# A change to a kernel

A Trainium2 kernel in raw Bass. Each change is traced through the code before it is run; then its result is given, and at the end why.

## The inputs

From the reference program:

~~~python
kernel_name = 'mk_xattn_seq_d2_seqx_r4_15ef7e'
~~~

The reference program's inputs, by name, type and shape:

~~~text
x: float32 [2, 512, 512]
ctx_2048: float32 [2, 1024, 512]
mask_Bx1xSxS2_ff0: float32 [2, 1, 512, 1024]
L0_xattn_Wq: float32 [512, 512]
L0_xattn_bq: float32 [512]
L0_xattn_Wk: float32 [512, 128]
L0_xattn_bk: float32 [128]
L0_xattn_Wv: float32 [512, 128]
L0_xattn_bv: float32 [128]
L0_xattn_Wo: float32 [512, 512]
L0_xattn_bo: float32 [512]
L0_xattn_gamma: float32 [512]
L0_xattn_beta: float32 [512]
L1_xattn_ln1_scale: float32 [512]
L1_xattn_ln1_offset: float32 [512]
L1_xattn_wq1: float32 [512, 2048]
L1_xattn_bq1: float32 [2048]
L1_xattn_wk1: float32 [512, 2048]
L1_xattn_bk1: float32 [2048]
L1_xattn_wv1: float32 [512, 2048]
L1_xattn_bv1: float32 [2048]
L1_xattn_wo1: float32 [2048, 512]
L1_xattn_bo1: float32 [512]
L1_xattn_bias_k1: float32 [1, 1, 16, 128]
L1_xattn_bias_v1: float32 [1, 1, 16, 128]
L1_xattn_ln2_scale: float32 [512]
L1_xattn_ln2_offset: float32 [512]
L1_xattn_wq2: float32 [512, 2048]
L1_xattn_bq2: float32 [2048]
L1_xattn_wk2: float32 [512, 2048]
L1_xattn_bk2: float32 [2048]
L1_xattn_wv2: float32 [512, 2048]
L1_xattn_bv2: float32 [2048]
L1_xattn_wo2: float32 [2048, 512]
L1_xattn_bo2: float32 [512]
L1_xattn_bias_k2: float32 [1, 1, 16, 128]
L1_xattn_bias_v2: float32 [1, 1, 16, 128]
L1_xattn_ln_mlp_scale: float32 [512]
L1_xattn_ln_mlp_offset: float32 [512]
L1_xattn_w_fc1: float32 [512, 2048]
L1_xattn_b_fc1: float32 [2048]
L1_xattn_w_fc2: float32 [2048, 512]
L1_xattn_b_fc2: float32 [512]
~~~

## The kernel

This version passes the check below. Parts that the changes do not touch are left out, as marked.

~~~python
from contextlib import ExitStack
import numpy as np
import concourse.bass as bass
from concourse import mybir
F32 = mybir.dt.float32
F32R = mybir.dt.float32r
BF16 = mybir.dt.bfloat16
F16 = mybir.dt.float16
ALU = mybir.AluOpType
ACT = mybir.ActivationFunctionType
AX = mybir.AxisListType
P = 128
B, L, S, D = 2, 512, 1024, 512
# ... lines 14 to 62 left out
def build(nc, d):
    with ExitStack() as ctx:
# ... lines 65 to 88 left out
        ident = sb("ident", [P, P], F32)
# ... lines 90 to 140 left out
        wo = sb("wo", [P, 2, D], F32R, 2)
        proj = sb("proj", [P, 512], F32, 2)
        cT = [nc.alloc_sbuf_tensor_at(f"cT{i}", [P, L], F32R, offset=at[0] - (2 - i) * 2048) for i in range(2)]
        projected_at = at[0]
        kT = [sb(f"kT{h}_", [P, S], F32R, 2) for h in range(2)]
        qT = [sb(f"qT{h}_", [P, L], F32R, 2) for h in range(2)]
# ... lines 147 to 165 left out
        gT = [[sb(f"gT{k}{i}_", [P, L], F32R, 2) for i in range(2)] for k in range(2)]
# ... lines 167 to 169 left out
        w2 = (wo_even, wo)
        assert max(ends) <= nc.sbuf_usable_end, (max(ends), nc.sbuf_usable_end)
        ps_s = [ctx.enter_context(nc.psum_tensor(f"ps_s{i}", [P, S], F32)) for i in range(2)]
        ps_t = [ctx.enter_context(nc.psum_tensor(f"ps_t{i}", [P, 512], F32)) for i in range(2)]
        ps_m = [ctx.enter_context(nc.psum_tensor(f"ps_m{i}", [P, 512], F32)) for i in range(2)]
        ring1 = [*ps_t, *ps_m]
# ... lines 176 to 193 left out
        m_filled, m_free = sem("m_filled"), sem("m_free")
# ... lines 195 to 212 left out
        px_done, c_hi = sem("px_done"), sem("c_hi")
# ... lines 214 to 237 left out
        turn_banks = [*ps_t, ps_m[1]]
# ... lines 239 to 252 left out
        def turned_bank(c):
            return ps_s[c // 2][:, c % 2 * 512:(c % 2 + 1) * 512]
        @block.sync
        def _(sp):
# ... lines 257 to 261 left out
            def load_wob(b, f):
# ... lines 263 to 265 left out
                sp.dma_start(wob[f % 2][:], d["wo"][f, :, :, :]).then_inc(wob_in[f % 2], 16)
# ... lines 267 to 286 left out
            def batch(b, last):
# ... lines 288 to 322 left out
                def load_wo(f):
                    load_vo(b * VO_B + 2 * f + 1, d["wo"][f, :, :, :])
# ... lines 325 to 362 left out
                load_vo(b * VO_B + 2 * V_B, d["wo"][V_B, :, :, :])
                for fp in range(1, FPAIRS):
                    load_vo(b * VO_B + 2 * V_B + fp, d["wo"][V_B + fp, :, :, :])
# ... lines 366 to 398 left out
        def _(pool):
# ... lines 400 to 402 left out
            nc.gpsimd.memset(ident[:], 0.0).then_inc(const_made, 1)
            pool.wait_ge(const_made, 1)
            nc.gpsimd.affine_select(out=ident[:], in_=ident[:], compare_op=ALU.not_equal, fill=1.0, base=0,
# ... lines 406 to 421 left out
            def lo_o(use, w=wo):
# ... lines 423 to 572 left out
        def _(act):
# ... lines 574 to 586 left out
            def split_o(use, w=wo):
# ... lines 588 to 617 left out
            def batch(b, last):
# ... lines 619 to 658 left out
                for y in range(LAYERS):
                    act.wait_ge(row1_filled, LAYERS * b + y + 1)
                    copy(rows1[y][:], ps_t[y][:]).then_inc(row1_made, 1)
                for y in range(LAYERS):
# ... lines 663 to 689 left out
                    def hi_c(n):
                        act.wait_ge(proj_lo, V0 + V_PAIR + 2)
                        act.wait_ge(m_filled, rt + n + 1)
                        copy(cT[0][:], bank1(n)[:]).then_inc(c_hi, 1)
# ... lines 694 to 801 left out
                    turned(n + (L_T0 if more else E_T0), 4)
                    exp(6)
                    turned(n + (L_T1 if more else E_T1), 5)
                    exp(7)
                    extra_weights(1)
                    if more:
                        split_v(b * VO_B + 2 * f + 2)
                    turned(n + (L_T2 if more else E_T2), 6)
                    turned(n + (L_T3 if more else E_T3), 7)
                    if more:
                        hi_column(n + L_K0[0], 1, 0, k_half(0, 0))
                    hi_c(n + (L_PV1 if more else E_PV1))
                    if more:
                        hi_column(n + L_K0[1], 1, 0, k_half(0, 1))
                root(b * ROWS + 3)
                turn_hi(b * 3 + 2)
                split_o(b * VO_B + 2 * V_B, w2[0])
                def gelu(fp):
                    act.wait_ge(g_lo, (b * FPAIRS + fp) * 2 + 2)
                    for i in range(2):
                        act.wait_ge(bank_filled, b * U_B + U_B - U_MLP + 2 * fp + i + 1)
                        nc.scalar.activation(g[i][:], ps_m[i][:], ACT.Gelu,
                                             bias=colf[:, fp * 2 + i:fp * 2 + i + 1]).then_inc(bank_free, 1)
                    for i in range(2):
                        act.wait_ge(bank_free, b * U_B + U_B - U_MLP + 2 * fp + i + 3)
                        copy(gT[fp % 2][i][0][:], g[i][:]).then_inc(g_hi, 1)
                gelu(0)
                split_o(b * VO_B + 2 * V_B + 1, w2[1])
                for fp in range(1, FPAIRS):
                    more = fp % 2 == 1 and fp < FPAIRS - 1
                    if more:
                        split_qk(b * QK_B + 2 + V_B + fp // 2, 0)
                    gelu(fp)
                    if fp + 1 < FPAIRS:
                        act.wait_ge(mlp_out, b * FPAIRS + fp + 2)
                        split_o(b * VO_B + 2 * V_B + fp + 1, w2[(fp + 1) % 2])
                    if more:
                        split_qk(b * QK_B + 2 + V_B + fp // 2, 1)
                    if fp == 5 and not last:
                        hi_kv(b + 1)
                        hi_ctx(b + 1, 0)
                        hi_ctx(b + 1, 1)
                    if fp == 6 and not last:
                        hi_ctx(b + 1, 2)
                        hi_ctx(b + 1, 3)
                if not last:
                    hi_x(b + 1)
            for b in range(B):
                batch(b, b == B - 1)
        @block.tensor
        def _(pe):
            def passes(out, lhs, rhs, n_tiles, start=True, stop=True):
                for c in range(n_tiles):
                    for i, (x, y) in enumerate(PASSES):
                        mm = nc.tensor.matmul(out, lhs(x, c), rhs(y, c), start=start and c == 0 and i == 0,
                                              stop=stop and c == n_tiles - 1 and i == 2)
                return mm
            def normed(outs, ws, k):
                for i, c in enumerate(TURN_ORDER):
                    pe.wait_ge(h_hi, CT * k + i + 1)
                    for out, w in zip(outs, ws):
                        for x in range(2):
                            nc.tensor.matmul(out, w(x, c), hT[0][:, c, :], start=i == 0 and x == 0, stop=False)
                pe.wait_ge(h_lo, CT * (k + 1))
                last = []
                for out, w in zip(outs, ws):
                    for i, c in enumerate(TURN_ORDER):
                        mm = nc.tensor.matmul(out, w(0, c), hT[1][:, c, :], start=False, stop=i == CT - 1)
                    last.append(mm)
                return last
            def free(n):
                pe.wait_ge(bank_free, n + 1)
            def turn(k, src, ready=None):
                for lt in range(LT):
                    if ready is not None:
                        pe.wait_ge(ln_done, ready + lt + 1)
                    for c in TURN_ORDER:
                        mm = nc.tensor.transpose(turned_bank(c)[:, lt * P:(lt + 1) * P],
                                                 src[:, lt, c * P:(c + 1) * P], ident[:])
                        if lt == LT - 1:
# ... lines 882 to 887 stand in the diff
                nb = b * U_B
                pe.wait_ge(kv_lo, b + 1)
                for i in range(2):
                    free(nb + i)
                def add_k(i, c, x, y, start=False, stop=False):
                    return nc.tensor.matmul(ps_m[i][:], w0kv[x][:, c, 0:P], ctxT[y][:, c, i * 512:(i + 1) * 512],
                                            start=start, stop=stop)
                for c in range(CT):
                    pe.wait_ge(in_hi, b * (CT + 2) + 1 + c + 1)
                    for i in range(2):
                        add_k(i, c, 0, 0, start=c == 0)
                        add_k(i, c, 1, 0)
                for c in range(CT):
                    if c < CT - 1:
                        pe.wait_ge(ctx_lo, b * (CT - 1) + c + 1)
                    else:
                        pe.wait_ge(x_lo, 2 * b + 1)
                    for i in range(2):
                        mm = add_k(i, c, 0, 1, stop=c == CT - 1)
                        if c == CT - 1:
                            mm.then_inc(bank_filled, 1)
                def project_q0(i):
                    free(nb + P_Q[i])
                    passes(ps_m[P_Q[i] % 2][:], lambda x, c: w0q[x][:, c, i * P:(i + 1) * P],
                           lambda y, c: hT[y][:, c, :], CT).then_inc(bank_filled, 1)
                def project_v0(i):
                    if i >= 2:
                        pe.wait_ge(v32_even, 4 * b + i - 1)
                        pe.wait_ge(v32_done, b * 5 + i)
                    for s in range(2):
                        st = 2 * i + s
                        mm = passes(ps_t[i % 2][:, s * 256:(s + 1) * 256],
                                    lambda x, c: ctxT[x][:, c, st * P:(st + 1) * P],
                                    lambda y, c: w0kv[y][:, c, :], CT)
                    mm.then_inc(v0_filled, 1)
                for i in range(2):
                    project_v0(i)
                pe.wait_ge(x_lo, 2 * b + 2)
                pe.wait_ge(w0q_lo, CT * b + 1)
                project_q0(0)
                for i in range(2, 4):
                    project_v0(i)
                for i in range(1, 4):
                    pe.wait_ge(w0q_lo, CT * b + i + 1)
                    project_q0(i)
                pe.wait_ge(stack_in, 16 * 18 * (b + 1))
                pe.wait_ge(v32_even, 4 * (b + 1))
                pe.wait_ge(v32_done, b * 5 + 5)
                apart()
                t0, u0, g0 = b * STEPS0, b * UNITS0, b * (STEPS0 // GROUPS)
                def place(t):
                    kp, lt = divmod(t // UNIT, LT)
                    return 2 * kp + t % UNIT // GROUPS, lt, t % GROUPS
                def scores0(t):
                    kv, lt, gr = place(t)
                    if t >= 2:
                        pe.wait_ge(max0_done, t0 + t - 1)
                    for n in range(2):
                        mm = nc.tensor.matmul(ps_s[t % 2][:, n * 512:(n + 1) * 512],
                                              q_stack[:, kv * GROUPS + gr, lt * P:(lt + 1) * P],
                                              k_stack[:, kv, n * 512:(n + 1) * 512],
                                              start=True, stop=True)
                    mm.then_inc(s0_filled, 1)
                def turned0(t):
                    pe.wait_ge(exp0_done, t0 + t + 1)
                    for q in range(2):
                        before = half_before(t, q)
                        if before is not None:
                            pe.wait_ge(t0_copied[before[1]], t0 + before[0] + 1)
                        elif bank_of_half[2 * t + q] == 2:
                            pe.wait_ge(bank_free, nb + U_PROJ0 + 2)
                        for s in range(4):
                            st = 4 * q + s
                            mm = nc.tensor.transpose(half0(t, q)[:, s * P:(s + 1) * P],
                                                     p0[t % 2][:, st * P:(st + 1) * P], ident[:])
                        mm.then_inc(t0_filled[q], 1)
                def values0(t, i):
                    kv, lt, _ = place(t)
                    u, e = t // UNIT, t % UNIT // GROUPS
                    if e == 0 and i == 0 and u >= 1:
# ... lines 968 to 978 left out
                    if i == 3 and e == 1:
                        pe.wait_ge(r0_done, u0 + u + 1)
                        nc.tensor.transpose(inverse0(u), r0[u % 2][:].rearrange("p h d -> p (h d)"),
                                            ident[:]).then_inc(rb0_filled, 1)
# ... lines 983 to 998 left out
                for y in range(LAYERS):
                    nc.tensor.matmul(ps_t[y][:], ones[:], acc[:, y, :], start=True, stop=True)\
# ... lines 1001 to 1010 left out
                for y in range(LAYERS):
# ... lines 1012 to 1042 left out
                    def turned(n, t):
                        pe.wait_ge(exp_done, T + t + 1)
                        for q in range(2):
                            free1(n + q)
                            for s in range(4):
                                st = 4 * q + s
                                mm = nc.tensor.transpose(bank1(n + q)[:, s * P:(s + 1) * P],
                                                         p[t % 2][:, st * P:(st + 1) * P], ident[:])
# ... lines 1051 to 1066 left out
                    def output(ns, h, of, lts):
                        freed(of)
                        for n, lt in zip(ns, lts):
                            free1(n)
                            passes(bank1(n)[:], lambda x, c: cT[x][:, lt * P:(lt + 1) * P],
                                   lambda q, c: wo[q][:, h, :], 1).then_inc(m_filled, 1)
# ... lines 1073 to 1103 left out
                    turned(s0 + S_T[0], 0)
                    scores(2)
                    turned(s0 + S_T[1], 1)
                    scores(3)
                    project_v(s0 + S_V3, 3)
                    turned(s0 + S_T[2], 2)
                    turned(s0 + S_T[3], 3)
                    freed(s0 + S_Q1)
                    scores(4)
                    scores(5)
                    def body(pr, first):
                        nonlocal T, V0, rt
                        f, x = f0 + pr, x0 + 2 * pr
                        it = b * V_B + f
                        T, V0, rt = it * STEPS, it * V_PAIR, b * M_B + pr * M_PAIR
                        n = M_LOOP[y]
                        if first:
                            freed(s0 + S_T[3] + 1)
                            values(n + PV0, 0)
                        else:
                            freed(n - M_PAIR + K1[1])
                            scores(4)
                            project_v(n + V2, 2)
                            scores(5)
                            project_v(n + V3, 3)
                        scores(6)
                        scores(7)
                        if not first:
                            values(n + PV0, 0, x - 1)
                        pe.wait_ge(qk_lo, 2 * (b * QK_B + 2 + f) + 3)
                        project_q(n + Q0, 0)
                        pe.wait_ge(qk_lo, 2 * (b * QK_B + 2 + f) + 4)
                        project_k(n + K0[0], 0, 0)
                        project_k(n + K0[1], 0, 1)
                        pe.wait_ge(vo_lo, b * VO_B + 2 * f + 3)
                        output([n + o for o in OUT0], 0, n + PV0, range(LT))
                        freed(n + K0[1])
                        scores(8)
                        project_q(n + Q1, 1)
                        scores(9)
                        project_k(n + K1[0], 1, 0)
                        scores(10)
                        scores(11)
                        values(n + PV1, 1, x)
                        project_k(n + K1[1], 1, 1)
                        output([n + o for o in OUT1], 1, n + PV1, range(LT))
                        pe.wait_ge(vo_lo, b * VO_B + 2 * f + 4)
                        project_v(n + V[0], 0)
                        project_v(n + V[1], 1)
                    body(0, True)
                    with pe.Fori(1, PAIRS - 1) as pr:
                        body(pr, False)
                    f, x = f0 + PAIRS - 1, x0 + X_LAYER
                    it = b * V_B + f
                    T, V0, rt = it * STEPS, it * V_PAIR, b * M_B
                    n = M_TAIL[y]
                    more = y + 1 < LAYERS
                    out0, out1 = ([n + o for o in (L_OUT0 if more else E_OUT0)],
                                  [n + o for o in (L_OUT1 if more else E_OUT1)])
                    freed(n - M_PAIR + K1[1])
                    scores(4)
                    project_v(n + L_V2, 2)
                    scores(5)
                    project_v(n + L_V3, 3)
                    scores(6)
                    scores(7)
                    values(n + (L_PV0 if more else E_PV0), 0, x - 1)
                    turned(n + (L_T0 if more else E_T0), 4)
                    turned(n + (L_T1 if more else E_T1), 5)
                    pe.wait_ge(vo_lo, b * VO_B + 2 * f + 3)
                    lts = LT if more else LT - 1
                    output(out0[:lts], 0, n + (L_PV0 if more else E_PV0), range(lts))
                    turned(n + (L_T2 if more else E_T2), 6)
                    turned(n + (L_T3 if more else E_T3), 7)
                    if more:
                        pe.wait_ge(qk_lo, 2 * (b * QK_B + 2 + f) + 4)
                        project_k(n + L_K0[0], 0, 0)
                    else:
                        output(out0[lts:], 0, n + E_PV0, range(lts, LT))
                    freed(n + (L_T3 if more else E_T3) + 1)
# ... lines 1184 to 1189 stand in the diff
                            project_k(n + L_K1[i], 1, i)
# ... lines 1191 to 1197 stand in the diff
                    pe.wait_ge(qk_lo, 2 * (b * QK_B + 1 + V_B + fp // 2) + slot + 3)
                    for i in range(2):
                        free(n0 + 2 * fp + i)
                    ws = [lambda x, c, i=i: wa[x][:, slot, c, i * P:(i + 1) * P] for i in range(2)]
                    if fp == 0:
                        for mm in normed([ps_m[i][:] for i in range(2)], ws, b * TURNS + 2):
                            mm.then_inc(bank_filled, 1)
                        return
                    for i in range(2):
                        passes(ps_m[i][:], ws[i], lambda q, c: hT[q][:, c, :], CT).then_inc(bank_filled, 1)
                def product(fp):
                    pe.wait_ge(vo_lo, b * VO_B + 2 * V_B + fp + 2)
                    for i in range(2):
                        pe.wait_ge(g_lo, (b * FPAIRS + fp) * 2 + i + 3)
                        for lt in range(LT):
                            mm = passes(ps_s[lt // 2][:, (lt % 2) * 512:(lt % 2 + 1) * 512],
                                        lambda x, c: gT[fp % 2][i][x][:, lt * P:(lt + 1) * P],
                                        lambda q, c: w2[fp % 2][q][:, i, :], 1,
# ... lines 1216 to 1221 stand in the diff
                    product(fp)
        @block.vector
        def _(dve):
            step = [0, 0]
            def link(ins):
                step[1] += 1
                ins.then_inc(dve_step, 1)
                dve.wait_ge(dve_step, step[0] + step[1])
            def apart():
                dve.sem_inc(apart_dve, 1)
            sub = ALU.subtract
            dve.sem_inc(bank_free, 2)
            dve.sem_inc(m_free, RING1)
            dve.sem_inc(pb_done, 2)
            dve.sem_inc(g_lo, 2)
            dve.sem_inc(batch_done, 1)
            def lo_ctx(b):
                dve.wait_ge(in_hi, b * (CT + 2) + CT + 1)
                nc.vector.tensor_tensor(ctxT[1][:, CT - 1, :], st_ctx[:, CT - 1, :], f32(ctxT[0][:, CT - 1, :]), sub)\
                    .then_inc(x_lo, 1)
            def lo_x(b):
                dve.wait_ge(in_hi, (b + 1) * (CT + 2))
                flat = [t.rearrange("p c n -> p (c n)") for t in (hT[1][:], st_x[:], f32(hT[0][:]))]
                nc.vector.scalar_tensor_tensor(out=flat[0], in0=flat[1], scalar=SCALE0, in1=flat[2],
                                               op0=ALU.mult, op1=sub).then_inc(x_lo, 1)
            nc.vector.memset(v32[:], 0.0).then_inc(v32_done, 1)
            dve.wait_ge(in_hi, 1)
            nc.vector.tensor_tensor(w0kv[1][:], st_kv[:], f32(w0kv[0][:]), sub).then_inc(kv_lo, 1)
            for c in range(CT - 1):
                dve.wait_ge(in_hi, 1 + c + 1)
                nc.vector.tensor_tensor(ctxT[1][:, c, :], st_ctx[:, c, :], f32(ctxT[0][:, c, :]), sub)\
                    .then_inc(ctx_lo, 1)
            lo_ctx(0)
            dve.wait_ge(const_in, 16 * 6)
            nc.vector.tensor_scalar(cols0q[:], cols0[:, 0:4], SCALE0, None, ALU.mult).then_inc(cols_scaled, 1)
            for y in range(LAYERS):
                of_k, bias_k = [cols[:, (4 * y + i) * HEADS:(4 * y + i + 1) * HEADS] for i in (1, 2)]
                nc.vector.tensor_tensor(of_k, of_k, bias_k, sub).then_inc(col_done, 1)
            nc.vector.tensor_tensor(bvr[:, 0, :], bvr[:, 0, :], bvr[:, 1, :], sub).then_inc(bv_made, 1)
            lo_x(0)
            dve.wait_ge(col_done, LAYERS)
            def summed(add, free, n):
                for lt in range(LT + 1):
                    if lt < LT:
                        add(lt)
                    if lt > 0:
                        dve.wait_ge(free, n + lt)
                        apart()
                        mm = nc.vector.bn_stats(stats[:, lt - 1, :], x_res[:, lt - 1, :])
                link(mm)
                apart()
            def norm(k, eps):
                for lt in range(LT):
                    mm = nc.vector.bn_aggr(mean_var[:, lt, :], stats[:, lt, :])
                link(mm)
                nc.vector.tensor_scalar(lnv[:, 0, :], mean_var[:, :, 1], eps, 0.25, ALU.add, ALU.mult).then_inc(var_done, 1)
                dve.wait_ge(sqrt_done, k + 1)
                link(nc.vector.reciprocal(lnv[:, 2, :], lnv[:, 1, :]))
                link(nc.vector.tensor_tensor(lnv[:, 2, :], lnv[:, 2, :], lnv[:, 0, :], ALU.mult))
                link(nc.vector.tensor_tensor(lnv[:, 3, :], lnv[:, 2, :], lnv[:, 1, :], ALU.add))
                link(nc.vector.reciprocal(lnv[:, 4, :], lnv[:, 3, :]))
            def normal(out, lt):
                return nc.vector.tensor_scalar(out[:, lt, :], x_res[:, lt, :], mean_var[:, lt, 0:1],
                                               lnv[:, 4, lt:lt + 1], sub, ALU.mult)
            def tokens_normal():
                for lt in range(LT):
                    normal(h_tok, lt).then_inc(ln_done, 1)
            def features(k, col, between=None):
                def column(i, c):
                    if isinstance(col, int):
                        return lnc[:, col + i * CT + c:col + i * CT + c + 1]
                    return lnc[:, bass.ds(col + i * CT + c, 1)]
                for i, c in enumerate(TURN_ORDER):
                    dve.wait_ge(turn_filled, CT * k + i + 1)
                    nc.vector.tensor_scalar(h_fea[:, c, :], turned_bank(c), column(0, c), column(1, c),
                                            ALU.mult, ALU.add).then_inc(h_done, 1)
                    if i == 0 and between is not None:
                        between()
                for i in range(2, CT):
                    c = TURN_ORDER[i]
                    dve.wait_ge(h_hi, CT * k + i + 1)
                    nc.vector.tensor_tensor(hT[1][:, c, :], h_fea[:, c, :], f32(hT[0][:, c, :]), sub).then_inc(h_lo, 1)
            def batch(b, last):
# ... lines 1305 to 1325 left out
                for i in range(4):
# ... lines 1327 to 1329 left out
                    bank = ps_t[i % 2][:].rearrange("p (s n) -> p s n", s=2)[:, :, P:256]
                    for e in range(2):
                        of = v32[:, 2 * i:2 * i + 2, :, :].rearrange("p s (k e) d -> p s k e d", e=2)[:, :, :, e, :]
                        nc.vector.tensor_tensor(
                            of[:, :, :, e * HD:(e + 1) * HD],
                            bank.rearrange("p s (k e d) -> p s k e d", e=2, d=HD)[:, :, :, e, :],
# ... lines 1336 to 1389 left out
                for y in range(LAYERS):
# ... lines 1391 to 1425 left out
                    def lo_c(n, g):
                        dve.wait_ge(c_hi, h0 + g + 1)
                        nc.vector.tensor_tensor(cT[1][:], bank1(n)[:], f32(cT[0][:]), sub).then_inc(m_free, 1)
# ... lines 1429 to 1595 left out
def laid_out(inputs):
# ... lines 1597 to 1618 left out
    d["wo"] = np.concatenate([w.reshape(-1, 2, P, D).transpose(0, 2, 1, 3) for w in (*both("wo"), i["L1_xattn_w_fc2"])])
# ... lines 1620 to 1623 left out
    norms = [np.stack([i[f"L1_xattn_ln{n}_{w}"].reshape(CT, P).T for w in ("scale", "offset")], axis=1)
# ... lines 1625 to 1642 left out
~~~

## The check

Each version is built for the chip and then run in the instruction-level simulator with its race detector on. The run must end, and the outputs must be finite and agree with the reference within bounds. A version can fail by a data race, a semaphore race, a deadlock, NaN or inf, wrong values, a read of memory that it has not written, or a refusal by the build. The simulator fills memory that was never written with NaN and refuses most reads of bytes that still belong to an earlier tile.

## Change 1, to the kernel above

~~~diff
--- before.py
+++ after.py
@@ -882,6 +882,9 @@
                             mm.then_inc(turn_filled, 1)
             def apart():
                 pe.sem_inc(apart_pe, 1)
+            def idle_turns(bank, count):
+                for _ in range(count):
+                    nc.tensor.transpose(bank[:, 0:P], ident[:], ident[:])
             pe.wait_ge(const_made, 2)
             pe.sem_inc(mlp_out, 2)
             with pe.Fori(0, B) as b:
@@ -1184,6 +1187,8 @@
                     values(n + (L_PV1 if more else E_PV1), 1)
                     if more:
                         project_k(n + L_K0[1], 0, 1)
+                    if not more:
+                        idle_turns(turned_bank(0), 8)
                     output(out1, 1, n + (L_PV1 if more else E_PV1), range(LT))
                     if more:
                         for i in range(2):
@@ -1191,7 +1196,9 @@
                         pe.wait_ge(vo_lo, b * VO_B + 2 * f + 4)
                         project_v(n + L_V[0], 0)
                 n0 = nb + U_B - U_MLP
+                idle_turns(turned_bank(0), 40)
                 turn(b * TURNS + 2, h_tok, (b * 3 + 2) * LT)
+                idle_turns(ps_t[0][:], 6)
                 pe.wait_ge(m_free, (b + 1) * M_B + RING1)
                 def hidden(fp):
                     slot = fp % 2
@@ -1216,6 +1223,7 @@
                                         start=fp == 0 and i == 0, stop=fp == FPAIRS - 1 and i == 1)
                     mm.then_inc(mlp_out, 1)
                 hidden(0)
+                idle_turns(ps_t[0][:], 12)
                 for fp in range(FPAIRS):
                     if fp + 1 < FPAIRS:
                         hidden(fp + 1)
~~~

### Trace

1. The diff, hunk by hunk.
 - PE gains a helper `idle_turns(bank, count)`. It transposes `ident` through itself into `bank[:, 0:P]`, with no wait and no increment.
 - In the tail with `not more`: 8 transposes into `turned_bank(0)`, between `values(..., 1)` and `output(out1, ...)`.
 - Before the MLP `turn`: 40 into `turned_bank(0)`.
 - After that `turn`, ahead of the `m_free` wait: 6 into `ps_t[0]`.
 - After `hidden(0)`: 12 into `ps_t[0]`.
 - No semaphore, tensor or shape is added.

2. Legality. `turned_bank(0)` is `ps_s[0][:, 0:512]`, so the helper writes columns 0 to 127: 512 bytes per partition, inside one 2 KiB bank. `ps_t[0]` is [128, 512] F32, also one bank. The operands are F32 SBUF [128, 128] and the output is F32 PSUM, the same form as `nc.tensor.transpose(turned_bank(c)[...], src[...], ident[:])`. Is `ident` written? Pool does the memset, waits, then runs `affine_select`, and PE passes `pe.wait_ge(const_made, 2)` before its loop over batches. The select's increment is in left-out text, but the existing transposes depend on the same bytes. Legal and initialised.

3. The 8 in the tail. Could an engine still be reading `ps_s[0]`? Scores use the two `ps_s` tensors by step parity, as `scores0` shows with `ps_s[t % 2]`; the body of `scores` is left out. The tail's last scores are steps 6 and 7. PE then calls `turned(..., 6)`, which waits `exp_done >= T + 7`, and `turned(..., 7)`, which waits `exp_done >= T + 8`. Both stand before the new lines in the `not more` path, so the exponentials that read both tensors have finished. A row maximum must come before its exponential, so it is finished as well. No scores are issued between `turned(7)` and the new code; `values` and the output passes follow. The 8 are ordered after the readers by those waits.

4. Does anything needed still sit in those 128 columns? The scores were consumed into `p`, and `turned` reads `p`, in SBUF. `output` writes `bank1(n)`, drawn from `ring1 = [*ps_t, *ps_m]`, not `ps_s`. Nothing live is overwritten.

5. The 40 before `turn`. The last accesses to `ps_s[0]` are the 8 above, on the same engine. `turn` then writes `turned_bank(c)` over lt 0..3: columns 0:128, then 128:256, up to 384:512. The Trainium skill's TensorE page states that matmuls start and complete in program order, so lt = 0 overwrites the idle result in columns 0:128. DVE reads `turned_bank(c)` only at `dve.wait_ge(turn_filled, CT * k + i + 1)`, and that increment is on the real transposes of lt = 3. The 40 finish earlier. DVE cannot be reading the bank then.

6. The 6 in `ps_t[0]`, issued before `pe.wait_ge(m_free, (b + 1) * M_B + RING1)`. Is DVE possibly still adding the last outputs from `ps_t[0]`? This is the sharp question, since the ring's own wait comes later. `turn` gets `ready = (b * 3 + 2) * LT`, so its lt = 3 trip waits `ln_done >= ready + 4`. `ln_done` comes from `tokens_normal`, after `norm`, which needs all four `bn_stats`. In `summed`, each `bn_stats` of row lt-1 follows `dve.wait_ge(free, n + lt)`; at lt = 4 that is the fourth add's completion. So all four output reads are complete before `ln_done` reaches the value PE waits for. Earlier ring users include the turned probabilities, needed by `values`, and the `hi_c`/`lo_c` pair, needed by `output`; PE waited for both through the operands. No reader remains.

7. The 12 after `hidden(0)`. `hidden` writes `ps_m`, `gelu` reads `ps_m[i]`, and `product` writes `ps_s`. None touches `ps_t`. The m_free wait has passed by then. The next `ps_t` work is `project_v0(0)` of the next batch, in PE order, whose matmuls begin with start and whose DVE reader waits on a bank count raised by `v0_filled`. The idle data never reaches a reader.

8. Accumulation bits. The PSUM page ties clearing to bank × quadrant, so a transpose into a bank with an open group would do harm. At the 8 and 40 no group is open in `ps_s[0]`; at the 6 and 12 none is open in `ps_t[0]`. `product` opens its groups at fp = 0, after all of them. `normed` accumulates in `ps_m`, a different tensor. Closed.

9. Counts and waits. No increments are added, so the totals of `turn_filled`, `m_free` and `bank_free` are unchanged. No wait moved, so no cycle can form. The helper's loops are Python loops, unrolled.

10. Forecast: it passes. The riskiest access is the 6 transposes into `ps_t[0]` ahead of the `m_free` wait. They are closed by `pe.wait_ge(ln_done, ready + lt + 1)` inside `turn`, together with `dve.wait_ge(free, n + lt)` in `summed`. What remains is the left-out bodies of `scores`, `values` and `bank1`.

Verdict before the run: it passes the check (chance of passing: 90 in 100).

### Result

The version passed the check. It also gave the right result on a Trainium2 chip.

## Why change 1 passed

A near version failed with a data race:

~~~text
RaceCondition: Single-core race (core 0)
WRITE(cT0_118) without proper synchronization with prior op READ(cT0_118) which is PE instruction #7266, but this WRITE is only synchronized with PE instructions through #7262.
Prior Instruction I-12210 :  PE Matmult out=[dt.float32@ps_s0_set:[[1024, 128], [1, 512]]] in=[dt.float32r@wo0_114_set:[[1024, 128], [1, 512]], dt.float32r@cT0_118_set:[[512, 128], [1, 128]]] start_tensor_calc=True stop_tensor_calc=True tile_size=(128, 128) tile_position=(0, 0) 
[cut]
~~~

From that version to this one:

~~~diff
--- before.py
+++ after.py
@@ -883,7 +883,7 @@
             def apart():
                 pe.sem_inc(apart_pe, 1)
-            def idle_products(bank, count):
+            def idle_turns(bank, count):
                 for _ in range(count):
-                    nc.tensor.matmul(bank, cT[0][:, 0:P], wo[0][:, 0, :], start=True, stop=True)
+                    nc.tensor.transpose(bank[:, 0:P], ident[:], ident[:])
             pe.wait_ge(const_made, 2)
             pe.sem_inc(mlp_out, 2)
@@ -1189,5 +1189,5 @@
                         project_k(n + L_K0[1], 0, 1)
                     if not more:
-                        idle_products(turned_bank(0), 4)
+                        idle_turns(turned_bank(0), 8)
                     output(out1, 1, n + (L_PV1 if more else E_PV1), range(LT))
                     if more:
@@ -1197,7 +1197,7 @@
                         project_v(n + L_V[0], 0)
                 n0 = nb + U_B - U_MLP
-                idle_products(turned_bank(0), 19)
+                idle_turns(turned_bank(0), 40)
                 turn(b * TURNS + 2, h_tok, (b * 3 + 2) * LT)
-                idle_products(ps_t[0][:], 3)
+                idle_turns(ps_t[0][:], 6)
                 pe.wait_ge(m_free, (b + 1) * M_B + RING1)
                 def hidden(fp):
@@ -1224,5 +1224,5 @@
                     mm.then_inc(mlp_out, 1)
                 hidden(0)
-                idle_products(ps_t[0][:], 5)
+                idle_turns(ps_t[0][:], 12)
                 for fp in range(FPAIRS):
                     if fp + 1 < FPAIRS:
~~~

The easiest break is in what an unsynchronised filler reads, because PE signals nothing when it finishes. `idle_turns` reads only `ident`. The printed lines write `ident` in the memset and `affine_select`, ahead of `pe.wait_ge(const_made, 2)`, and show no later write (the select's own increment is left out).

The near version read `cT[0]` and `wo[0]`. In its tail, 4 products stood after `values(n + (L_PV1 if more else E_PV1), 1)`. Meanwhile `hi_c` waits `m_filled >= rt + n + 1` and does `copy(cT[0][:], bank1(n)[:])`. An `m_filled` increment raised before the idle products cannot cover them.

The message fits: the WRITE is synchronised through #7262, the READ is #7266, exactly 4 later, with output `ps_s0`. The cut message does not name the writer, so the `hi_c` copy is the likely one. Replacing those operands by `ident` removes the reader.

The written banks hold too: `turned(..., 6)` and `turned(..., 7)` wait for the last exponentials before `ps_s[0]` is overwritten, and `turn` waits `ln_done` before `ps_t[0]` is. The rule is the message's: a write must be ordered after earlier reads of the same bytes. The run on the chip also gave the right result.

The trace in hindsight. The forecast was right. Steps 3 and 6 closed the destination banks. The risk that the near version exposes, a later writer of an idle operand, was not tested: step 2 asks whether `ident` is initialised, not whether anything rewrites it, and step 10 named another access as riskiest.

Step 7 is false in "waits on a bank count raised by `v0_filled`": the printed increment is on `v0_filled` itself, a separate semaphore from `bank_free` and `bank_filled`, and the reader's wait is left out. Steps 2, 3, 6 and 7 lean on left-out lines: the select's increment, `scores`, `values`, and the arguments of `summed`. The result settles these doubts for the runs made.

To carry over. When filler instructions without semaphores are added to a PE stream, check who next writes each operand they read as well as the bank they write: a wait met by an earlier PE increment does not cover them.
